# Moving one prologue fp16 cast of the hidden tile from the scalar engine to GpSimd, with its semaphores and the order of GpSimd's prologue tail

A Trainium2 kernel in raw Bass, reviewed for correctness before it was run.

## The reference

~~~python
import numpy as np
import jax
import jax.numpy as jnp
def _softmax(x, axis=-1):
    return jax.nn.softmax(x, axis=axis)
def _gelu(x):
    return jax.nn.gelu(x, approximate=True)
def _silu(x):
    return jax.nn.silu(x)
def _sigmoid(x):
    return jax.nn.sigmoid(x)
def _layernorm(x, axis=-1, eps=1e-05):
    m = jnp.mean(x, axis=axis, keepdims=True)
    v = jnp.var(x, axis=axis, keepdims=True)
    return (x - m) / jnp.sqrt(v + eps)
def _scatter_add(tgt, idx, src, axis=0):
    return tgt.at[idx].add(src)
def _segment_sum(src, seg, n):
    return jax.ops.segment_sum(src, seg, n)
kernel_name = 'mk_seq_postln_d1_jaxref_r4_cb6094'
def setup_inputs(seed: int=0):
    np.random.seed(seed)
    _w = jnp.asarray
    def _L0_attn_setup():
        import jax, jax.numpy as jnp
        import numpy as np
        B, T, D = (4, 1024, 256)
        def _rmsnorm(y, w):
            return y * jax.lax.rsqrt(jnp.mean(y * y, axis=-1, keepdims=True) + 1e-06) * w
        key = jax.random.key(seed)
        ks = jax.random.split(key, 6)
        std = np.sqrt(2.0 / D).astype(np.float32)
        return {'x': jax.random.normal(ks[0], (B, T, D), dtype=jnp.float32), 'Wr': jax.random.normal(ks[1], (D, D), dtype=jnp.float32) * std, 'Wk': jax.random.normal(ks[2], (D, D), dtype=jnp.float32) * std, 'Wv': jax.random.normal(ks[3], (D, D), dtype=jnp.float32) * std, 'Wo': jax.random.normal(ks[4], (D, D), dtype=jnp.float32) * std, 'decay': jnp.ones((D,), dtype=jnp.float32) * 0.99, 'ln_w': jnp.ones((D,), dtype=jnp.float32)}
    _L0_attn_in = _L0_attn_setup()
    def _L0_ffn_setup():
        import jax, jax.numpy as jnp
        import numpy as np
        def _binarize(w):
            alpha = jax.lax.stop_gradient(jnp.mean(jnp.abs(w), axis=1, keepdims=True))
            bw = alpha * jnp.sign(w)
            return w + jax.lax.stop_gradient(bw - w)
        key = jax.random.key(seed)
        k1, k2, k3, k4, k5 = jax.random.split(key, 5)
        D, H = (256, 1024)
        x = jax.random.normal(k1, (64, 196, D), dtype=jnp.float32)
        w1 = jax.random.normal(k2, (H, D), dtype=jnp.float32) * 0.02
        b1 = jax.random.normal(k3, (H,), dtype=jnp.float32) * 0.02
        w2 = jax.random.normal(k4, (D, H), dtype=jnp.float32) * 0.02
        b2 = jax.random.normal(k5, (D,), dtype=jnp.float32) * 0.02
        return {'x': x, 'w1': w1, 'b1': b1, 'w2': w2, 'b2': b2}
    _L0_ffn_in = _L0_ffn_setup()
    _d = {'L0_attn_x': _L0_attn_in['x'], 'L0_attn_Wr': _L0_attn_in['Wr'], 'L0_attn_Wk': _L0_attn_in['Wk'], 'L0_attn_Wv': _L0_attn_in['Wv'], 'L0_attn_Wo': _L0_attn_in['Wo'], 'L0_attn_decay': _L0_attn_in['decay'], 'L0_attn_ln_w': _L0_attn_in['ln_w'], 'L0_ffn_w1': _L0_ffn_in['w1'], 'L0_ffn_b1': _L0_ffn_in['b1'], 'L0_ffn_w2': _L0_ffn_in['w2'], 'L0_ffn_b2': _L0_ffn_in['b2']}
    _x0 = _d['L0_attn_x']
    _d['L0_attn_x'] = jax.random.normal(jax.random.fold_in(jax.random.key(seed), 1), (8, 2048, 256), dtype=_x0.dtype)
    del _x0
    return _d
def reference(L0_attn_x, L0_attn_Wr, L0_attn_Wk, L0_attn_Wv, L0_attn_Wo, L0_attn_decay, L0_attn_ln_w, L0_ffn_w1, L0_ffn_b1, L0_ffn_w2, L0_ffn_b2):
    def _L0_attn_ref(x, Wr, Wk, Wv, Wo, decay, ln_w):
        import jax, jax.numpy as jnp
        import numpy as np
        B, T, D = (4, 1024, 256)
        def _rmsnorm(y, w):
            return y * jax.lax.rsqrt(jnp.mean(y * y, axis=-1, keepdims=True) + 1e-06) * w
        Bsz, Tlen, Dm = x.shape
        r = jax.nn.sigmoid(jnp.einsum('btd,ed->bte', x, Wr))
        k = jnp.einsum('btd,ed->bte', x, Wk)
        v = jnp.einsum('btd,ed->bte', x, Wv)
        dec = jax.nn.sigmoid(decay)
        log_decay = jnp.log(jnp.clip(dec, 1e-07))
        t = jnp.arange(Tlen, dtype=x.dtype)[:, None]
        scale = jnp.exp(t * log_decay[None, :])
        kv = k * v
        cum = jnp.cumsum(kv / jnp.clip(scale, 1e-10)[None], axis=1)
        state = cum * scale[None]
        y = _rmsnorm(r * state, ln_w)
        return jnp.einsum('btd,ed->bte', y, Wo)
    def _L0_ffn_ref(x, w1, b1, w2, b2):
        import jax, jax.numpy as jnp
        import numpy as np
        def _binarize(w):
            alpha = jax.lax.stop_gradient(jnp.mean(jnp.abs(w), axis=1, keepdims=True))
            bw = alpha * jnp.sign(w)
            return w + jax.lax.stop_gradient(bw - w)
        bw1 = _binarize(w1)
        h = jnp.einsum('bsd,hd->bsh', x, bw1) + b1
        h = jax.nn.gelu(h, approximate=False)
        bw2 = _binarize(w2)
        out = jnp.einsum('bsh,dh->bsd', h, bw2) + b2
        return out
    x = L0_attn_x
    x = _layernorm(x + _L0_attn_ref(x, L0_attn_Wr, L0_attn_Wk, L0_attn_Wv, L0_attn_Wo, L0_attn_decay, L0_attn_ln_w), axis=-1)
    x = _layernorm(x + _L0_ffn_ref(x, L0_ffn_w1, L0_ffn_b1, L0_ffn_w2, L0_ffn_b2), axis=-1)
    return x
_drawn_inputs = setup_inputs
def setup_inputs(seed=0):
    import zlib
    import numpy as np
    out = dict(_drawn_inputs(seed))
    spreads = {'L0_attn_decay': (0.9900000095367432, 0.2), 'L0_attn_ln_w': (1.0, 0.2)}
    factors = {'L0_ffn_b1': 8.0, 'L0_ffn_b2': 2.923}
    for name, (base, spread) in spreads.items():
        noise = np.random.default_rng([zlib.crc32(name.encode()), seed]).standard_normal(out[name].shape)
        drawn = base * np.exp(spread * noise) if base else spread * noise
        out[name] = jnp.asarray(drawn.astype(out[name].dtype))
    for name, factor in factors.items():
        out[name] = (out[name] * factor).astype(out[name].dtype)
    return out
~~~

## The kernel before

This version passed the check below.

Parts that the change does not touch are left out, as marked.

~~~python
import concourse.bass as bass
from concourse import mybir
from contextlib import ExitStack
P = 128
def postln_layer_kernel(nc, x, Wr, Wk, Wv, Wo, decay, ln_w, w1, b1, w2, b2, out):
    fp32, fp16, bf16 = mybir.dt.float32, mybir.dt.float16, mybir.dt.bfloat16
    ALU, ACT, AX = mybir.AluOpType, mybir.ActivationFunctionType, mybir.AxisListType
    B, T, D = x.shape
    H = w1.shape[0]
    CH = 512
    CPB = T // CH
    NCH = B * CPB
    TT = CH // P
    DC = D // P
    HC = H // P
    TOP = 16384.0
    X1S = 2048.0
    YTOP = 32768.0
    HTOP = 32768.0
    TINY_ROOT = 1e-15
    TINY = 1e-30
    EPS_RMS, EPS_LN = 1e-6, 1e-5
    CLIP_SCALE, LOG_CLIP = 1e-10, 23.025850929940457
    CLIP_DEC = 1e-7
# ... lines 25 to 27 left out
    with ctx:
        def sb(name, shape, dt=fp32):
            return ctx.enter_context(nc.sbuf_tensor(name, shape, dt))
        def sem(name):
            return ctx.enter_context(nc.semaphore(name))
# ... lines 33 to 52 left out
        x_sq = sb("x_sq", [P, TT, D], bf16)
        hid_scale = sb("hid_scale", [P, 1])
        decay_f = sb("decay_f", [P, DC, CH])
        clip_g = sb("clip_g", [P, DC, T])
# ... lines 57 to 111 left out
        x1_hi, x1_lo = x1_t[:, 0], x1_t[:, 1]
        hid = sb("hid", [P, HC, CH])
        hid_hi = sb("hid_hi", [P, HC, CH], fp16)
        hid_lo = sb("hid_lo", [P, HC, CH], fp16)
        z_st = sb("z_st", [P, TT, 6])
# ... lines 117 to 131 left out
        ps_o = ctx.enter_context(nc.psum_tensor("ps_o", [P, 2, CH], fp32))
        ps_f = ctx.enter_context(nc.psum_tensor("ps_f", [P, 2, CH], fp32))
        ps_r = ctx.enter_context(nc.psum_tensor("ps_r", [P, 3, CH], fp32))
        ps_s = ctx.enter_context(nc.psum_tensor("ps_s", [P, CH], fp32))
        f1_bank = [ps_f[:, 0, :], ps_f[:, 1, :], ps_r[:, 2, :]]
        NF = len(f1_bank)
# ... lines 138 to 141 left out
        x_bank, x_split = [ps_r[:, 1:3, :], ps_o, ps_f], [(x_hi, x_lo), (x1_hi, x1_lo), (x_hi, x_lo)]
        ps_sums = ps_s[:, 0:TT * TT]
        ps_bounds = ps_s[:, TT * TT:TT * TT + DC + 1]
        bounds_16 = bounds[:, :].bitcast(bf16)[:, 1::2]
        ps_wmax = ps_s[:, TT * TT + DC + 1:TT * TT + DC + 7]
        ps_rows = ps_s[:, P // 2:P // 2 + 2 * DC + HC]
        ps_womax = ps_f[:, 0, 0:2]
        ps_arow = ps_s[:, CH - D:CH]
        w_max_16 = w_max[:, :].bitcast(bf16)[:, 1::2]
        s_proj_in = [sem(f"proj_in_s{n}") for n in range(3)]
        s_wo_in, s_w1_in, s_w2_in = (sem(n) for n in ("wo_in_s", "w1_in_s", "w2_in_s"))
        s_rows_in, s_rows_t, s_rows, s_b2_in = (sem(n) for n in ("rows_in_s", "rows_t_s", "rows_s", "b2_in_s"))
        s_zeroed, s_ident, s_const = sem("zeroed_s"), sem("ident_s"), sem("const_s")
        s_wmax, s_wsum = sem("wmax_s"), sem("wsum_s")
        s_setup_pe, s_setup_ev, s_setup_v, s_setup_a = (sem(n) for n in ("setup_pe", "setup_ev", "setup_v", "setup_a"))
        s_sgn, s_sgn2, s_ready = sem("sgn_s"), sem("sgn2_s"), sem("weights_ready_s")
        s_w1T, s_w2T = sem("w1T_s"), sem("w2T_s")
        s_winv, s_wscl, s_proj_hi, s_alpha = sem("winv_s"), sem("wscl_s"), sem("proj_hi_s"), sem("alpha_s")
        s_clip, s_exp, s_nlog, s_excess = sem("clip_s"), sem("exp_s"), sem("neg_log_s"), sem("clip_excess_s")
        s_clip_pool = sem("clip_pool_s")
        s_lnw, s_wo_hi = sem("lnw_s"), sem("wo_hi_s")
        s_passed = [sem("passed_pool_s"), sem("passed_dve_s")]
        s_x_in = [sem(f"x_in_s{n}") for n in range(CPB)]
        s_xscl, s_xun = sem("xscl_s"), sem("xun_s")
        s_xtmp = sem("xtmp_s")
        s_tx, s_xh, s_xl, s_xt = sem("tx_s"), sem("xh_s"), sem("xl_s"), sem("xt_s")
        s_proj, s_r, s_kg, s_kvg = sem("proj_s"), sem("r_s"), sem("kg_s"), sem("kvg_s")
        s_scan, s_y, s_ysq, s_ysqs = sem("scan_s"), sem("y_s"), sem("ysq_s"), sem("ysqs_s")
        s_yq, s_yq2, s_yscl, s_yinv2, s_yh, s_yl = (sem(n) for n in (
            "yq_s", "yq2_s", "yscl_s", "yinv2_s", "yh_s", "yl_s"))
        s_bounds, s_xbounds = sem("bounds_s"), sem("xbounds_s")
        s_sums, s_root = sem("sums_s"), sem("root_s")
        s_fold, s_ypart, s_msall = sem("fold_s"), sem("ypart_s"), sem("msall_s")
        s_o, s_ms, s_rms, s_u = sem("o_s"), sem("ms_s"), sem("rms_s"), sem("u_s")
        s_ust, s_umv, s_uve, s_urstd = sem("ust_s"), sem("umv_s"), sem("uve_s"), sem("urstd_s")
        s_x1, s_t1, s_x1h, s_x1l, s_x1t = sem("x1_s"), sem("t1_s"), sem("x1h_s"), sem("x1l_s"), sem("x1t_s")
        s_hh_odd = sem("hh_odd_s")
        s_issued = sem("issued_s")
        s_f1, s_gelu, s_hh, s_hl = sem("f1_s"), sem("gelu_s"), sem("hh_s"), sem("hl_s")
        s_f2, s_zmul, s_x1b, s_zadd = sem("f2_s"), sem("zmul_s"), sem("x1b_s"), sem("zadd_s")
        s_diag, s_arow = sem("diag_s"), sem("arow_s")
        s_alpha2, s_hread, s_row = sem("alpha2_s"), sem("hidden_read_s"), sem("alpha2_row_s")
        s_xsq, s_xroot = sem("xsq_s"), sem("xroot_s")
        s_zst, s_zmv, s_zve, s_zrstd, s_zout = sem("zst_s"), sem("zmv_s"), sem("zve_s"), sem("zrstd_s"), sem("zout_s")
        s_zlast = sem("zlast_s")
        s_last_ve, s_x1h_half = sem("last_ve_s"), sem("x1h_half_s")
        s_uneg, s_ushift = sem("uneg_s"), sem("ushift_s")
        s_zneg, s_zshift = sem("zneg_s"), sem("zshift_s")
        s_stored = [sem(f"stored_s{n}") for n in range(CPB)]
        def stand_alone(eng):
            eng.sem_inc(s_passed[eng is nc.vector], 1)
        def steps_of(eng, prologue, step):
            prologue()
            with eng.Fori(0, B - 1) as b:
                for j in range(CPB):
                    step(b * CPB + j, b, j, NCH)
            for j in range(CPB):
                step((B - 1) * CPB + j, B - 1, j, CPB - j)
        def flat(t):
            return t.rearrange("p tt dc t -> p tt (dc t)")
        def banks(t):
            return t.rearrange("p a (b d) -> p (a b) d", d=D)
        def tile_groups(left):
            n = HC // 2 if left > 2 else 1
            return [slice(h, h + n) for h in range(0, HC, n)]
        POOL_TILES = [[3, 4], [2, 4, 6]]
        ACT_TILES = [[h for h in range(HC) if h not in tiles] for tiles in POOL_TILES]
        pairs = [slice(h, h + 2) for h in range(0, HC, 2)]
        block = ctx.enter_context(nc.Block())
        @block.sync
        def _(sp):
            def load(c, b, j):
                sp.dma_start(x_in[j][:, :, :], x_v[c]).then_inc(s_x_in[j], 16)
# ... lines 215 to 225 left out
            for n in range(CPB):
                sp.sem_inc(s_stored[n], 16)
            sp.sem_inc(s_zout, TT)
            sp.sem_inc(s_xt, 16)
            sp.sem_inc(s_x1t, 16)
            sp.sem_inc(s_zadd, 1)
            sp.dma_start(b2_row[:, :, :], b2.rearrange("(o n d) -> o n d", o=1, n=1).to_broadcast(
                [P, TT, D])).then_inc(s_b2_in, 16)
# ... lines 234 to 243 left out
            def step(i, b, j, left):
# ... lines 245 to 247 left out
                if left > 2:
                    sp.wait_ge(s_x1l, i + 2)
                    sp.wait_ge(s_f1, HC * i + HC)
                    sp.sem_inc(s_issued, 1)
                    transpose(x1_t, x1_st).then_inc(s_x1t, 16)
                if left > 3:
                    sp.wait_ge(s_xl, i + 4)
                    sp.wait_ge(s_proj, 6 * i + 18)
                    sp.sem_inc(s_issued, 1)
                    transpose(x_t, x_st).then_inc(s_xt, 16)
                if left == 2:
# ... lines 259 to 268 left out
        def _(pe):
            def transposes(dst, src, c, tts=range(TT)):
# ... lines 271 to 274 left out
                return last
            def TX(c, b, j, first=False, slot=0):
                if not first:
                    pe.wait_ge(s_kg, DC * c)
                    pe.wait_ge(s_kvg, DC * c)
                pe.wait_ge(s_x_in[j], 16 * b + 16)
                transposes(x_bank[slot][:, 0:DC, :], x_in[j], c).then_inc(s_tx, 1)
            def R(c, first, looped=True, ecs=range(DC), slot=0, ms=range(3)):
                if looped:
                    pe.wait_ge(s_xt, 16 * c - 16)
                pe.wait_ge(s_xh, c + 1)
                if not first:
                    pe.wait_ge(s_xl, c + 1)
                for ec in ecs:
                    for m in ms:
                        if m == 0 and (ec or slot):
                            pe.wait_ge(s_kg, DC * c + ec)
                        if m == 1 and (ec or slot):
                            pe.wait_ge(s_kvg, DC * c + ec)
                        if m == 2 and (ec or not first):
                            pe.wait_ge(s_r, DC * c + ec)
                        if m == 2 and not ec and looped:
                            pe.wait_ge(s_gelu, HC * c - 2 * HC + 6)
                        if first and not ec:
                            pe.wait_ge(s_proj_hi, m + 1)
                            if m:
                                pe.wait_ge(s_xl, c + 1)
                        n = 0
                        for w, xx in ((proj_hi, x_split[slot][0]), (proj_hi, x_split[slot][1]),
                                      (proj_lo, x_split[slot][0])):
                            if first and not ec and not m and n == DC:
                                pe.wait_ge(s_xl, c + 1)
                            if first and not ec and n == 2 * DC:
                                pe.wait_ge(s_setup_ev, m + 1)
                            for dc in range(DC):
# ... lines 310 to 318 left out
            def O(c, k, last_chunk=False):
# ... lines 320 to 323 left out
                pe.wait_ge(s_yh, c + 1)
                if k >= 2 and not last_chunk:
                    pe.wait_ge(s_zmul, 2 * c - 2)
                elif k == 1:
                    pe.wait_ge(s_u, TT)
                def high(tt):
                    for dc in range(DC):
                        for n, w in enumerate((wo_hi, wo_lo)):
                            nc.tensor.matmul(dst[:, tt, :], y_hi[:, dc, tt * P:(tt + 1) * P], w[:, dc, :],
                                             start=(dc == 0 and n == 0), stop=False)
                def low(tt):
                    for dc in range(DC):
# ... lines 336 to 346 left out
                low(3).then_inc(s_o, 1)
            def T1(c, j, first, tts=range(TT)):
                if not first:
                    pe.wait_ge(s_gelu, HC * c)
                for tt in tts:
                    pe.wait_ge(s_x1, TT * c + tt + 1)
                    last = transposes(ps_f[:, :, :], res[j], c, (tt,))
                last.then_inc(s_t1, 1)
            def F1(c, left, tiles=range(HC), moved=False, gates=2, sums_of=None):
# ... lines 356 to 359 left out
                for hc in tiles:
                    if hc == 0 and moved:
                        pe.wait_ge(s_gelu, HC * c)
                    if hc == NF - 1:
                        pe.wait_ge(s_r, DC * c + DC * min(left, gates))
                    if hc >= NF:
                        pe.wait_ge(s_gelu, HC * c + hc - NF + 1)
                    if sums_of is not None:
                        pe.wait_ge(s_yq, sums_of + 1)
                        if left > 3:
                            pe.wait_ge(s_xtmp, sums_of + 3)
                    for dc in range(DC):
                        for n, xx in enumerate((x1_hi, x1_lo)):
                            last = nc.tensor.matmul(f1_bank[hc % NF], w1T[:, hc, dc, :],
                                                    xx[:, :, dc, :], start=(dc == 0 and n == 0),
                                                    stop=(dc == DC - 1 and n == 1))
                            if dc == DC - 1 and n == 1:
                                last.then_inc(s_f1, 1)
                            if sums_of is not None and dc == DC - 1 and n == 0:
                                sum_rows(sums_of)
            def idle_products(bank, n):
# ... lines 381 to 400 left out
            def F2(c, left, pieces):
                if 0 in pieces[0][0] and pieces[0][1].start == 0:
                    pe.wait_ge(s_u, TT * c + 2 * TT)
                for tiles, hcs in pieces:
                    for hc in hcs:
                        if tiles[0] == 0:
                            pe.wait_ge(s_hl, HC * c + hc + 1)
                        for tt in tiles:
                            for n, hh in enumerate((hid_hi, hid_lo)):
                                last = nc.tensor.matmul(o_tok[:, tt, :], hh[:, hc, tt * P:(tt + 1) * P],
                                                        w2T[:, :, hc, :], start=(hc == 0 and n == 0),
                                                        stop=(hc == HC - 1 and n == 1))
                    if tiles[-1] % 2:
                        last.then_inc(s_f2, 1)
            def F2_four(c, j):
                pe.wait_ge(s_zmul, 2 * c)
                pe.wait_ge(s_u, TT * c + 2 * TT)
                def products(tts, hc):
                    pe.wait_ge(s_hl, HC * c + hc + 1)
                    for tt in tts:
                        for n, hh in enumerate((hid_hi, hid_lo)):
                            last = nc.tensor.matmul(z_bank[tt], hh[:, hc, tt * P:(tt + 1) * P], w2T[:, :, hc, :],
                                                    start=(hc == 0 and n == 0), stop=(hc == HC - 1 and n == 1))
# ... lines 424 to 527 left out
            def step(i, b, j, left):
                odd = [((1,), range(0, HC)), ((3,), range(0, HC))]
                if left > 2:
                    F2(i, left, [((0, 2), range(0, HC))] + odd)
                elif left > 1:
                    F2_four(i, j)
                else:
# ... lines 535 to 537 left out
                if left > 2:
# ... lines 539 to 546 left out
                    if left > 3:
                        R(i + 3, False)
                elif left > 1:
                    F1(i + 1, left - 1, range(2, HC))
            steps_of(pe, prologue, step)
        @block.scalar
        def _(act):
# ... lines 554 to 590 left out
            def gelu(c, tiles=range(HC)):
                for hc in tiles:
                    act.wait_ge(s_f1, HC * c + hc + 1)
                    nc.scalar.activation(hid[:, hc, :], f1_bank[hc % NF], ACT.Gelu,
                                         bias=b1c[:, hc:hc + 1],
                                         scale=f1_scale[:, hc:hc + 1]).then_inc(s_gelu, 1)
            def xsq(c, b, j, looped=False):
                act.wait_ge(s_x_in[j], 16 * b + 16)
# ... lines 599 to 611 left out
            def store(c, j):
                act.wait_ge(s_zout, TT * c + 2 * TT)
                act.sem_inc(s_issued, 1)
                act.dma_start(out_v[c], res[j][:, :, :]).then_inc(s_stored[j], 16)
            def store_first(c, j):
                act.wait_ge(s_zout, TT * c + TT + TT // 2)
                act.dma_start(out_v[c][:, 0:TT // 2], res[j][:, 0:TT // 2, :]).then_inc(s_stored[j], 16)
            def norm2(c, j, tts=range(TT), shift=z_shift, rstd=z_rstd):
                act.wait_ge(s_zshift, c + 1)
                for tt in tts:
                    nc.scalar.activation(res[j][:, tt, :], res[j][:, tt, :], ACT.Identity,
                                         bias=shift[:, tt:tt + 1], scale=rstd[:, tt:tt + 1]).then_inc(s_zout, 1)
            def hh(c, part):
                act.wait_ge(s_gelu, HC * c + part.stop)
                nc.scalar.activation(hid_hi[:, part, :], hid[:, part, :], ACT.Copy,
                                     scale=hid_scale[:, :]).then_inc(s_hh, part.stop - part.start)
            act.wait_ge(s_rows, 1)
            nc.scalar.activation(dec_c[:, 0, :], rows_c[:, 0:DC], ACT.Sigmoid).then_inc(s_setup_a, 1)
# ... lines 630 to 644 left out
            def clip_table(n):
                if n == 0:
                    act.wait_ge(s_clip, DC)
                elif n < 3:
                    act.wait_ge(s_clip_pool, DC * n)
                else:
# ... lines 651 to 681 left out
            def prologue():
# ... lines 683 to 687 left out
                xsq(1, 0, 1)
                r_gates(0, 0, (0,))
                clip_table(1)
                xh(1, 1, slot=1)
                signs(w1_in, w1_sgn, s_w1_in, s_sgn)
                ysq(0, (0,))
                r_gates(0, 0, (1,))
                wo_split_hi()
                xsq(2, 0, 2)
                ysq(0, (1,))
                r_gates(1, 1, (0,))
                clip_table(2)
                yh(0)
                xh(2, 2, slot=2)
                clip_excess(3)
                clip_table(3)
                nc.scalar.activation(warm[:, :], ones_col[:, :], ACT.Gelu)
                r_gates(1, 1, (1,))
                signs(w2_in, w2_sgn, s_w2_in, s_sgn2)
                act.wait_ge(s_ysqs, 1)
                ysq(1, (0,), y=y_second)
                xsq(3, 0, 3, looped=True)
                alphas1()
                r_gates(2, 2, (0,))
                x1h(0, 1)
                ysq(1, (1,), y=y_second)
                r_gates(2, 2, (1,))
                alphas2((0,))
                yh(1, y_second)
                act.wait_ge(s_ready, 1)
                gelu(0, range(0, 2))
                act.wait_ge(s_ready, 2)
                hh(0, pairs[0])
                gelu(0, range(2, 3))
                alphas2((1,))
                gelu(0, range(3, 4))
                hh(0, pairs[1])
                gelu(0, range(4, 6))
                hh(0, pairs[2])
                gelu(0, range(6, 8))
                hh(0, pairs[3])
                x1h_rows(1, 1)
                xh_rows(3, 3)
                take_alpha2_row()
            def second_part(i, b, j, left):
                hh(i, tile_groups(left)[1])
                r_gates(i + 2, (j + 2) % CPB, (0,))
                norm1(i + 1, b + (j + 1) // CPB, (j + 1) % CPB)
                x1h_rows(i + 1, (j + 1) % CPB)
                r_gates(i + 2, (j + 2) % CPB, (1,))
                if left > 3:
                    xh_rows(i + 3, (j + 3) % CPB)
            def step(i, b, j, left):
                if left > 2:
                    ysq(i + 2, (0,))
                    if left > 4:
                        xsq(i + 4, b + 1, j, looped=True)
                    ysq(i + 2, (1,))
                if left > 3:
                    gelu(i + 1, range(0, 3))
                    yh(i + 2)
                    gelu(i + 1, range(3, HC - 2))
                    hh(i + 1, tile_groups(left - 1)[0])
                    gelu(i + 1, range(HC - 2, HC))
                    second_part(i + 1, b + (j + 1) // CPB, (j + 1) % CPB, left - 1)
                    norm2(i, j)
                elif left > 1:
                    if left > 2:
                        gelu(i + 1, range(0, 2))
                        yh(i + 2)
                    for part in tile_groups(left - 1):
                        if part.start > 1 or left == 2:
                            gelu(i + 1, range(part.start, part.stop))
                        if part.start in ACT_TILES[left == 2]:
                            hh(i + 1, part)
                if left == 3:
                    norm1(i + 2, b + (j + 2) // CPB, (j + 2) % CPB)
# ... lines 765 to 775 left out
        def _(dve):
# ... lines 777 to 807 left out
            def scan_state(c, j, ec):
                dve.wait_ge(s_kvg, DC * c + ec + 1)
                first = state[(j + 1) % 2][:, ec, CH - 1:CH] if j % CPB else 0.0
                nc.vector.tensor_tensor_scan(state[j % 2][:, ec, :], decay_f[:, ec, :], kvg[:, ec, :], first,
                                             ALU.mult, ALU.add).then_inc(s_scan, 1)
            def scan_gate(c, j, ec, y=y):
# ... lines 814 to 831 left out
            def mean_sq(c):
# ... lines 833 to 837 left out
                nc.vector.tensor_reduce(ms[:, :], ms_all[:, :, :], AX.X, ALU.add).then_inc(s_ms, 1)
            def residual1(c, j, src=o_tok, first=False):
                dve.wait_ge(s_rms, c + 1)
                if not first:
                    dve.wait_ge(s_x1, TT * c)
                for tt in range(TT):
# ... lines 844 to 851 left out
                    nc.vector.bn_stats(u_st[:, tt, :], u[:, tt, :]).then_inc(s_ust, 1)
                dve.wait_ge(s_ust, TT * c + TT)
                stand_alone(dve)
                for tt in range(TT):
                    nc.vector.bn_aggr(u_mv[:, tt, :], u_st[:, tt, :]).then_inc(s_umv, 1)
            def norm1(c, b, j):
                dve.wait_ge(s_urstd, c + 1)
                dve.wait_ge(s_stored[j], 16 * b + 16)
                for tt in range(TT):
                    nc.vector.tensor_scalar(res[j][:, tt, :], u[:, tt, :], u_mv[:, tt, 0:1], u_rstd[:, tt:tt + 1],
                                            ALU.subtract, ALU.mult).then_inc(s_x1, 1)
            def xl_rows(c, j):
                dve.wait_ge(s_xh, c + 1)
                nc.vector.scalar_tensor_tensor(out=x_st[:, 1], in0=x_in[j][:, :, :], scalar=x_scl[:, j, 0:1],
                                               in1=x_st[:, 0], op0=ALU.mult, op1=ALU.subtract).then_inc(s_xl, 1)
            def x1l_rows(c, j):
                dve.wait_ge(s_x1h, c + 1)
                nc.vector.scalar_tensor_tensor(out=x1_st[:, 1], in0=res[j][:, :, :], scalar=X1S,
                                               in1=x1_st[:, 0], op0=ALU.mult, op1=ALU.subtract).then_inc(s_x1l, 1)
            def x1l_half(c, half):
                tts = slice(2 * half, 2 * half + 2)
                if half:
                    dve.wait_ge(s_x1h, c + 1)
                else:
                    dve.wait_ge(s_x1h_half, 1)
                last = nc.vector.scalar_tensor_tensor(out=flat(x1_lo[:, tts]), in0=banks(ps_f[:, :, :])[:, tts, :],
                                                      scalar=X1S, in1=flat(x1_hi[:, tts]), op0=ALU.mult,
                                                      op1=ALU.subtract)
                if half:
                    last.then_inc(s_x1l, 1)
            def x1l(c):
                dve.wait_ge(s_x1h, c + 1)
                nc.vector.scalar_tensor_tensor(out=flat(x1_lo), in0=banks(ps_f[:, :, :]), scalar=X1S,
                                               in1=flat(x1_hi), op0=ALU.mult,
                                               op1=ALU.subtract).then_inc(s_x1l, 1)
            def hl(c, part, tail=None, first=False):
                if first:
                    dve.wait_ge(s_hh, part.stop)
                elif tail is None:
                    dve.wait_ge(s_hh, HC * c + (HC // 2 if part.stop <= HC // 2 else HC))
                elif part.start in POOL_TILES[tail]:
                    dve.wait_ge(s_hh_odd,  len(POOL_TILES[0]) * tail + POOL_TILES[tail].index(part.start) + 1)
                else:
                    dve.wait_ge(s_hh, HC * (NCH - 2) + len(ACT_TILES[0]) * tail +
                                ACT_TILES[tail].index(part.start) + 1)
                nc.vector.scalar_tensor_tensor(out=hid_lo[:, part, :], in0=hid[:, part, :], scalar=hid_scale[:, :],
                                               in1=hid_hi[:, part, :], op0=ALU.mult,
                                               op1=ALU.subtract).then_inc(s_hl, part.stop - part.start)
            def zmul(c, halves, four=False):
                for half in halves:
                    src = (ps_r if half else ps_o)[:, 0:2, 0:D] if four else o_tok[:, 2 * half:2 * half + 2, :]
                    dve.wait_ge(s_f2, 2 * c + half + 1)
                    nc.vector.tensor_tensor(z_t[:, 2 * half:2 * half + 2, :], src, alpha2_row[:, :, :],
                                            ALU.mult).then_inc(s_zmul, 1)
            def zadd(c, j):
                dve.wait_ge(s_zmul, 2 * c + 2)
                dve.wait_ge(s_x1b, 16 * c + 16)
                nc.vector.tensor_tensor(res[j][:, :, :], z_t[:, :, :], res[j][:, :, :], ALU.add).then_inc(s_zadd, 1)
            def z_last(c, j):
                dve.wait_ge(s_x1b, 16 * c + 16)
                groups = [(slice(0, 2), ps_o[:, 0:2, 0:D]), (slice(2, 4), ps_r[:, 0:2, 0:D])]
                for n, (tts, src) in enumerate(groups):
                    dve.wait_ge(s_f2, 2 * c + tts.stop)
                    nc.vector.tensor_tensor(z_t[:, tts, :], src, alpha2_row[:, 0:tts.stop - tts.start, :],
                                            ALU.mult).then_inc(s_zmul, 1)
                    dve.wait_ge(s_zmul, 2 * c + n + 1)
                    nc.vector.tensor_tensor(res[j][:, tts, :], z_t[:, tts, :], res[j][:, tts, :],
                                            ALU.add).then_inc(s_zadd, 1)
                    dve.wait_ge(s_zadd, c + n + 2)
                    for tt in range(tts.start, tts.stop):
                        nc.vector.bn_stats(z_st[:, tt, :], res[j][:, tt, :]).then_inc(s_zst, 1)
                    dve.wait_ge(s_zst, TT * c + tts.stop)
                    if n == 0:
# ... lines 925 to 1027 left out
            def hidden_bound():
# ... lines 1029 to 1033 left out
                nc.vector.tensor_reduce(w_max[:, 5:6], hid_bound[:, 1, :], AX.X, ALU.max).then_inc(s_wmax, 1)
                nc.vector.tensor_scalar_mul(f1_scale[:, :], alpha1[:, :], 1.0 / (D * X1S)).then_inc(s_ready, 1)
            def hidden_scale():
                dve.wait_ge(s_wsum, 5)
                nc.vector.tensor_scalar_max(w_max[:, 5:6], ps_wmax[:, 5:6], TINY).then_inc(s_hread, 1)
                dve.wait_ge(s_hread, 1)
                link(nc.vector.reciprocal(w_scl[:, 5:6], w_max[:, 5:6]))
                nc.vector.tensor_scalar_mul(hid_scale[:, :], w_scl[:, 5:6], HTOP).then_inc(s_ready, 1)
            def prologue():
                dve.wait_ge(s_exp, DC)
# ... lines 1044 to 1058 left out
                kvs(1, 1, 1)
                residual1(0, 0, first=True)
                ustats(0)
                dve.wait_ge(s_exp, 3 * DC)
# ... lines 1063 to 1075 left out
                ustats(1)
                hl(0, pairs[0], first=True)
                hl(0, pairs[1], first=True)
                norm1(1, 0, 1)
                hl(0, pairs[2], first=True)
                hl(0, pairs[3], first=True)
                x1l_rows(1, 1)
                scan_gate(2, 2, 0)
                scans(2, 2, 1)
                dve.wait_ge(s_row, TT // 2)
            def first_part(i, b, j, left):
# ... lines 1087 to 1091 left out
                if left > 2:
                    ustats(i + 1)
                    kvs(i + 2, (j + 2) % CPB, 0, between=lambda: hl(i, pairs[0]))
                    for part in pairs[1:]:
                        hl(i, part)
                    x1l_rows(i + 1, (j + 1) % CPB)
# ... lines 1098 to 1112 left out
            def step(i, b, j, left):
# ... lines 1114 to 1128 left out
                if left > 3:
                    zstats(i, j)
                elif left == 1:
                    z_last(i, j)
                    norm2_last_half(i, j)
# ... lines 1134 to 1146 left out
        def _(pool):
# ... lines 1148 to 1156 left out
            def x1b(c, j, last=False):
# ... lines 1158 to 1160 left out
                else:
                    pool.wait_ge(s_zadd, c + 1)
                pool.sem_inc(s_issued, 1)
                pool.dma_start(res[j][:, :, :], b2_row[:, :, :], accum_op=ALU.add).then_inc(s_x1b, 16)
            def y_scale(c):
# ... lines 1166 to 1191 left out
            def root_u_last(c):
# ... lines 1193 to 1196 left out
                nc.gpsimd.tensor_tensor(u_shift[:, :], u_neg[:, :], u_rstd[:, :], ALU.mult).then_inc(s_ushift, 1)
            def root_u(c, shifted=False):
                pool.wait_ge(s_umv, TT * c + TT)
                stand_alone(pool)
# ... lines 1201 to 1208 left out
            def hh_odd(c, part):
                pool.wait_ge(s_gelu, HC * c + part.stop)
                nc.gpsimd.tensor_scalar(hid_hi[:, part, :], hid[:, part, :], hid_scale[:, :], 1.0, ALU.mult,
                                        ALU.mult).then_inc(s_hh_odd, 1)
            def root_z(c):
                pool.wait_ge(s_zmv, TT * c + TT)
# ... lines 1215 to 1223 left out
            def z_last(c, j):
                first = slice(0, 2)
                pool.wait_ge(s_last_ve, 1)
                nc.gpsimd.tensor_tensor(last_rstd[:, first], last_ve[:, first], neg_half[:, first],
                                        ALU.pow).then_inc(s_zrstd, 1)
                pool.wait_ge(s_zshift, c)
                nc.gpsimd.tensor_scalar(z_neg[:, first], z_mv[:, first, 0], -1.0, 1.0, ALU.mult,
                                        ALU.mult).then_inc(s_zneg, 1)
                pool.wait_ge(s_zrstd, c + 1)
                pool.wait_ge(s_zneg, c + 1)
                nc.gpsimd.tensor_tensor(last_shift[:, :], z_neg[:, first], last_rstd[:, first],
                                        ALU.mult).then_inc(s_zshift, 1)
                second = slice(2, TT)
# ... lines 1237 to 1255 left out
            pool.wait_ge(s_setup_v, 1)
            for dc in range(DC):
                nc.gpsimd.tensor_scalar(decay_f[:, dc, :], steps[:, 0:CH], 0.0, dec_c[:, 0, dc:dc + 1],
                                        ALU.mult, ALU.add)
            scales(0, 0)
            pool.wait_ge(s_fold, 2)
            nc.gpsimd.tensor_copy(fold[:, 1:TT, :], fold[:, 0:1, :].to_broadcast([P, TT - 1, P // TT]))
            pool.wait_ge(s_setup_a, 2)
            nc.gpsimd.tensor_scalar(neg_log[:, :], dec_c[:, 1, :], -1.0, 1.0, ALU.mult, ALU.mult).then_inc(s_nlog, 1)
            def clip_logs_pool(n):
                pool.wait_ge(s_setup_a, 2)
                part = slice(n * CH, (n + 1) * CH)
                for dc in range(DC):
                    nc.gpsimd.tensor_scalar(clip_g[:, dc, part], steps[:, part], dec_c[:, 1, dc:dc + 1], -LOG_CLIP,
                                            ALU.mult, ALU.min).then_inc(s_clip_pool, 1)
            clip_logs_pool(1)
            pool.wait_ge(s_winv, 1)
            unscales(0, 0)
            def prologue():
                scales(1, 1)
                unscales(1, 1)
                clip_logs_pool(2)
                ysqs(0)
                y_scale(0)
                y_unscale(0)
                scales(2, 2)
                unscales(2, 2)
                root_rms(0)
                root_u(0)
                ysqs(1)
                y_scale(1)
                y_unscale(1)
                root_rms(1)
                scales(3, 3)
                unscales(3, 3)
                diagonal()
                pool.wait_ge(s_b2_in, 16)
                x1b(0, 0)
                root_u(1, True)
            def step(i, b, j, left):
                if left == 2:
                    x1b(i + 1, (j + 1) % CPB, last=True)
                if left > 2:
                    ysqs(i + 2)
                    y_scale(i + 2)
                    y_unscale(i + 2)
                if left > 2:
                    root_rms(i + 2)
                if left in (2, 3):
                    for h in POOL_TILES[left == 2]:
                        hh_odd(i + 1, slice(h, h + 1))
                if left > 4:
                    scales(i + 4, j)
                    unscales(i + 4, j)
                if left == 3:
                    root_u_last(i + 2)
                    x1b(i + 1, (j + 1) % CPB, last=True)
                if left > 1:
                    root_z(i)
                else:
                    z_last(i, j)
                if left > 3:
                    root_u(i + 2, True)
                    x1b(i + 1, (j + 1) % CPB)
            steps_of(pool, prologue, step)
_INS = ['L0_attn_x', 'L0_attn_Wr', 'L0_attn_Wk', 'L0_attn_Wv', 'L0_attn_Wo', 'L0_attn_decay', 'L0_attn_ln_w',
        'L0_ffn_w1', 'L0_ffn_b1', 'L0_ffn_w2', 'L0_ffn_b2']
_OUTS = [((8, 2048, 256), 'float32')]
def kernel(**inputs):
    import numpy as _np
    import concourse.bacc as _bacc
    from concourse import mybir as _mybir
    from concourse.bass_utils import run_bass_kernel_spmd as _run
    nc = _bacc.Bacc("TRN2", target_bir_lowering=False, num_devices=1)
    arrays, args = {}, []
    for name in _INS:
        a = _np.ascontiguousarray(inputs[name])
        arrays[f"in_{name}_dram"] = a
        args.append(nc.dram_tensor(f"in_{name}_dram", a.shape, _mybir.dt.from_np(a.dtype), kind="ExternalInput").ap())
    for i, (shape, dtype) in enumerate(_OUTS):
        dt = _mybir.dt.from_np(_np.dtype(dtype))
        args.append(nc.dram_tensor(f"out_{i}_dram", shape, dt, kind="ExternalOutput").ap())
# ... lines 1338 to 1342 left out
~~~

## The change

The prologue's scalar-engine queue is crowded, so the fp16 high part of hidden tiles 2 and 3 of chunk 0 is now produced on GpSimd, with the same `tensor_scalar` form as `hh_odd`. A new semaphore `s_hh_pool` tells the vector engine when that cast is done. The scalar engine still adds 2 to `s_hh`, so every later absolute count stays valid. `root_u(1, True)` moves ahead of `x1b(0, 0)` so that `norm1(1)` gets its reciprocal root earlier, as the loop body already does.

~~~diff
--- before.py
+++ after.py
@@ -174,9 +174,9 @@
         s_fold, s_ypart, s_msall = sem("fold_s"), sem("ypart_s"), sem("msall_s")
         s_o, s_ms, s_rms, s_u = sem("o_s"), sem("ms_s"), sem("rms_s"), sem("u_s")
         s_ust, s_umv, s_uve, s_urstd = sem("ust_s"), sem("umv_s"), sem("uve_s"), sem("urstd_s")
         s_x1, s_t1, s_x1h, s_x1l, s_x1t = sem("x1_s"), sem("t1_s"), sem("x1h_s"), sem("x1l_s"), sem("x1t_s")
-        s_hh_odd = sem("hh_odd_s")
+        s_hh_odd, s_hh_pool = sem("hh_odd_s"), sem("hh_pool_s")
         s_issued = sem("issued_s")
         s_f1, s_gelu, s_hh, s_hl = sem("f1_s"), sem("gelu_s"), sem("hh_s"), sem("hl_s")
         s_f2, s_zmul, s_x1b, s_zadd = sem("f2_s"), sem("zmul_s"), sem("x1b_s"), sem("zadd_s")
         s_diag, s_arow = sem("diag_s"), sem("arow_s")
@@ -720,9 +720,9 @@
                 hh(0, pairs[0])
                 gelu(0, range(2, 3))
                 alphas2((1,))
                 gelu(0, range(3, 4))
-                hh(0, pairs[1])
+                act.sem_inc(s_hh, 2)
                 gelu(0, range(4, 6))
                 hh(0, pairs[2])
                 gelu(0, range(6, 8))
                 hh(0, pairs[3])
@@ -884,9 +884,11 @@
                 nc.vector.scalar_tensor_tensor(out=flat(x1_lo), in0=banks(ps_f[:, :, :]), scalar=X1S,
                                                in1=flat(x1_hi), op0=ALU.mult,
                                                op1=ALU.subtract).then_inc(s_x1l, 1)
             def hl(c, part, tail=None, first=False):
-                if first:
+                if first and part.start == 2:
+                    dve.wait_ge(s_hh_pool, 1)
+                elif first:
                     dve.wait_ge(s_hh, part.stop)
                 elif tail is None:
                     dve.wait_ge(s_hh, HC * c + (HC // 2 if part.stop <= HC // 2 else HC))
                 elif part.start in POOL_TILES[tail]:
@@ -1288,11 +1290,15 @@
                 root_rms(1)
                 scales(3, 3)
                 unscales(3, 3)
                 diagonal()
+                pool.wait_ge(s_gelu, 4)
+                pool.wait_ge(s_ready, 2)
+                nc.gpsimd.tensor_scalar(hid_hi[:, pairs[1], :], hid[:, pairs[1], :], hid_scale[:, :], 1.0, ALU.mult,
+                                        ALU.mult).then_inc(s_hh_pool, 1)
+                root_u(1, True)
                 pool.wait_ge(s_b2_in, 16)
                 x1b(0, 0)
-                root_u(1, True)
             def step(i, b, j, left):
                 if left == 2:
                     x1b(i + 1, (j + 1) % CPB, last=True)
                 if left > 2:
~~~

## The check

The check is the build for the chip, then a run in the instruction-level simulator with its race detector on. The run must end, and the outputs must be finite and agree with the reference within bounds. The ways it can end:

A. it passes
B. a data race: two accesses to the same memory (SBUF, PSUM or DRAM) that nothing orders, a PSUM bank conflict among them
C. a semaphore race: a wait that different increments can meet, or an increment or clear that is not ordered with a wait and can change what the wait sees
D. deadlock or hang: instructions wait on each other for ever, whether the build finds the cycle, the simulator stops, or the run times out
E. NaN or inf turns up in an output or on the way
F. wrong values: finite, but they differ from the reference by more than the check allows
G. a read of memory that was never written or still holds another tile's data, or an access out of bounds
H. the build refuses the kernel: no space, an operand or instruction that the hardware rules do not allow, or a check of the builder such as low-precision accumulation
I. the chip stops the program with an error

## The review, before the run

**`s_hh`, the place that deserves the least trust.** Before the change, every `s_hh` increment in chunk 0 came from a completing activation, so the increments arrived in FIFO order. Now the scalar stream is `hh(0, pairs[0])` (+2 on completion), gelu 2, `alphas2((1,))`, gelu 3, `act.sem_inc(s_hh, 2)`, gelu 4 and 5, `hh(0, pairs[2])`.

The bare `sem_inc` is sequencer work. The Trainium skill (PSUM — Partial Sum Buffer) says that the sequencer waits only for earlier instructions to be dispatched, so an increment on such an instruction is not a completion signal.

DVE runs `hl(0, pairs[0], first=True)`, which is `dve.wait_ge(s_hh, part.stop)` with `part.stop` = 2. The count starts at 0. Both the +2 of `hh(0, pairs[0])` and the +2 of the `sem_inc` can take it to 2. If the second arrives first, DVE reads `hid_hi[:, 0:2]` before the scalar engine has written it.

The next question is whether anything orders the first increment before the second.
- `hh(0, pairs[0])` follows gelu 0 and 1.
- Gelu 2 and gelu 3 wait for `s_f1` at 3 and 4. F1's tile 3 waits only for `s_gelu` ≥ 1, which is gelu 0.
- No visible wait in between observes `s_hh` or anything produced after `hh(0, pairs[0])`. `alphas2` is not shown, but it handles weight scales and has no reason to depend on the cast.
- Gelu 3 need only be dispatched, not complete, before the `sem_inc`.

In likely timing the cast finishes first, so the values would probably be right. The order is still not enforced. The kernel itself treats issue and completion as distinct on one engine: `hh` waits for its own engine's `s_gelu`, and `ustats` waits for `s_ust`.

**Other `s_hh` waits.** Pair 2 needs 6 = 2+2+2 and pair 3 needs 8, and each needs every earlier increment. Chunk 0 still totals 8, so the loop's `HC * c + ...` and the tail's `HC * (NCH - 2) + ...` remain correct. Only the wait at 2 is ambiguous.

**`s_hh_pool`.** It has one increment and one wait at 1, used only when `first and part.start == 2`. Safe.

**Pool's inputs.** `pool.wait_ge(s_gelu, 4)` covers `hid[:, 2:4]`, since gelus complete in order. `s_ready` ≥ 2 is the increment on the `hid_scale` write. Any ordering that the scalar engine held before gelu 3, such as over scratch aliases, reaches Pool through `s_gelu`.

**`hid_hi[:, 2:4]` readers and reuse.** DVE waits for `s_hh_pool`. PE's F2 waits for `s_hl`, which DVE raises after that read. Chunk 1's gelu and cast come behind F1 and F2 on PE, as they already had to for DVE's own read of `hid`. Pool's read and write are ordered transitively. Safe.

**Deadlock.** Pool now waits for gelu 3 before `root_u(1)`. Gelu 3 needs F1 tile 3, `alphas2` and `s_ready`, none of which needs `s_urstd` ≥ 2. `s_umv` ≥ 8 comes from `ustats(1)`, ahead of the `hl` calls. DVE waits for `s_hh_pool` before `norm1(1)` waits for `s_urstd`, and Pool produces them in that order. Gelus 4 to 7 do not wait for Pool. No cycle found.

**`x1b(0, 0)` after `root_u(1, True)`.** They touch different buffers, and `zadd` waits for `s_x1b` explicitly. The loop body already uses this order. Safe.

**Operands and numerics.** The operands are SBUF only, with fp32 in, fp16 out and a [P, 1] scalar, as in `hh_odd`. `HTOP` = 32768 fits fp16, and `hid_lo` takes the residual of whatever was rounded. About 115 semaphores are in use against the 256 on the core, of which some are reserved.

The doubt would be closed by the 2 counted on an activation's completion, or by a wait for `s_hh` ≥ 2 in front of the `sem_inc`. Neither is present.

Chances: A 33%, B 10%, C 50%, D 3%, E 0.5%, F 1.5%, G 0.5%, H 1%, I 0.5%.

Forecast: C.

## The result

The version failed with a semaphore race.

~~~text
SemaphoreRace: DVE (I-3172) waits for semaphore $187 hh_s >= 2, which can be met by Activation (I-2341) (incremented it to 2) and also by Activation (I-2349) (incremented it to 4): on hardware the wait may pass after either.
~~~

## The repair

A later version passed the same check. Against the failing version:

~~~diff
--- before.py
+++ after.py
@@ -715,26 +715,27 @@
                 alphas2((0,))
                 yh(1, y_second)
                 act.wait_ge(s_ready, 1)
                 gelu(0, range(0, 2))
                 act.wait_ge(s_ready, 2)
                 hh(0, pairs[0])
                 gelu(0, range(2, 3))
                 alphas2((1,))
                 gelu(0, range(3, 4))
-                act.sem_inc(s_hh, 2)
                 gelu(0, range(4, 6))
                 hh(0, pairs[2])
                 gelu(0, range(6, 8))
                 hh(0, pairs[3])
                 x1h_rows(1, 1)
                 xh_rows(3, 3)
                 take_alpha2_row()
+                act.wait_ge(s_hh, HC - 2)
+                act.sem_inc(s_hh, 2)
             def second_part(i, b, j, left):
                 hh(i, tile_groups(left)[1])
                 r_gates(i + 2, (j + 2) % CPB, (0,))
                 norm1(i + 1, b + (j + 1) // CPB, (j + 1) % CPB)
                 x1h_rows(i + 1, (j + 1) % CPB)
                 r_gates(i + 2, (j + 2) % CPB, (1,))
                 if left > 3:
                     xh_rows(i + 3, (j + 3) % CPB)
             def step(i, b, j, left):
@@ -882,19 +883,19 @@
             def x1l(c):
                 dve.wait_ge(s_x1h, c + 1)
                 nc.vector.scalar_tensor_tensor(out=flat(x1_lo), in0=banks(ps_f[:, :, :]), scalar=X1S,
                                                in1=flat(x1_hi), op0=ALU.mult,
                                                op1=ALU.subtract).then_inc(s_x1l, 1)
             def hl(c, part, tail=None, first=False):
                 if first and part.start == 2:
                     dve.wait_ge(s_hh_pool, 1)
                 elif first:
-                    dve.wait_ge(s_hh, part.stop)
+                    dve.wait_ge(s_hh, max(2, part.start))
                 elif tail is None:
                     dve.wait_ge(s_hh, HC * c + (HC // 2 if part.stop <= HC // 2 else HC))
                 elif part.start in POOL_TILES[tail]:
                     dve.wait_ge(s_hh_odd,  len(POOL_TILES[0]) * tail + POOL_TILES[tail].index(part.start) + 1)
                 else:
                     dve.wait_ge(s_hh, HC * (NCH - 2) + len(ACT_TILES[0]) * tail +
                                 ACT_TILES[tail].index(part.start) + 1)
                 nc.vector.scalar_tensor_tensor(out=hid_lo[:, part, :], in0=hid[:, part, :], scalar=hid_scale[:, :],
                                                in1=hid_hi[:, part, :], op0=ALU.mult,
~~~

## Which parts matter

Each of these was run through the same check:

- only the part of the repair at lines 724 to 724 (from `act.sem_inc(s_hh, 2)`) of the failing version: deadlocked ("DeadlockException: Deadlock detected! / simulate(): machine quiescent with 16 timeline(s) still parked — deadlock: /   core 0 I-2384: parked on DeviceAcquire { device: Engine { engine: Activation, component: WAIT_STAGE }, role: OTHER, parts: DeviceParts { mask: 65535, mode: 0 } }")
- only the part of the repair at lines 732 to 732 (from `def second_part(i, b, j, left):`) of the failing version: failed with a semaphore race, as before
- only the part of the repair at lines 891 to 891 (from `dve.wait_ge(s_hh, part.stop)`) of the failing version: failed with a semaphore race, as before
- the repair without its part at lines 724 to 724 (from `act.sem_inc(s_hh, 2)`) of the failing version: failed with a semaphore race, as before
- the repair without its part at lines 732 to 732 (from `def second_part(i, b, j, left):`) of the failing version: deadlocked ("DeadlockException: Deadlock detected! / simulate(): machine quiescent with 16 timeline(s) still parked — deadlock: /   core 0 I-2506: parked on DeviceAcquire { device: Engine { engine: Activation, component: WAIT_STAGE }, role: OTHER, parts: DeviceParts { mask: 65535, mode: 0 } }")
- the repair without its part at lines 891 to 891 (from `dve.wait_ge(s_hh, part.stop)`) of the failing version: passed the check

## Why

**The fault.** In the scalar engine's prologue, the cast of pair 1 was replaced by a bare `act.sem_inc(s_hh, 2)`. Before the change, every chunk-0 increment of `s_hh` came from a completing cast. Now two sources can supply the first 2:
- `hh(0, pairs[0])` adds 2 when its activation completes.
- `act.sem_inc(s_hh, 2)` adds 2 from the instruction stream and is attached to no activation.

DVE's `hl(0, pairs[0], first=True)` executes `dve.wait_ge(s_hh, part.stop)` with `part.stop` = 2, and the count starts at 0. In the simulated run the cast raised it to 2 and the bare increment raised it to 4. Nothing printed orders the second after the first. The gelus in between wait for `s_f1`, and F1's tile 3 needs only `s_gelu` ≥ 1. So the tool reports I-2341 and I-2349 as two increments that can each meet "hh_s >= 2".

Of the waits printed, only that one is ambiguous. In the failing version pair 2 waits for 6 and pair 3 for 8. The `sem_inc` precedes both later casts in program order, so each count needs the matching cast.

**What removes it.** Line 724 of the failing version decides. With `act.sem_inc(s_hh, 2)` deleted there, the wait at 2 can be met only by `hh(0, pairs[0])`. Every tested combination that kept the line raced as before.

The deletion alone deadlocked. The prologue then adds 2+2+2 = 6.
- DVE's `hl(0, pairs[3], first=True)` waits for 8, ahead of `x1l_rows(1, 1)` in DVE's order.
- The next `s_hh` increments on the scalar engine are chunk 1's casts, behind chunk 1's gelus, hence behind F1 of chunk 1.
- F1 needs the transpose that sync issues only after `s_x1l` ≥ 2, which `x1l_rows(1, 1)` supplies.

So DVE waits for casts that wait for DVE.

**The insertion at line 732.** `act.wait_ge(s_hh, HC - 2)` followed by `act.sem_inc(s_hh, 2)` restores chunk 0's total of 8. Without it, but with the new DVE waits, the prologue can pass at 2, 4 and 6. Later absolute counts are then 2 short: after both of chunk 1's casts the sum is 6+8 = 14, while `hl(1, ...)` for the upper tiles waits for 16. That run deadlocked. Both deadlock messages, as printed, name only a parked Activation instruction, so the exact place where each run stopped is inferred from the code.

**The change at line 891.** `max(2, part.start)` makes pairs 2 and 3 wait for 4 and 6. The repair without it passed, with waits of 6 and 8: pair 2 waits for pair 3's cast, and pair 3 for the late increment. These waits are later but sound. The line lets DVE start earlier and has no part in removing the race.

**Cure or silencing.** Lines 724 and 732 cure it. The bare increment now stands behind a wait that only three counted casts can satisfy, so it can supply nothing but the step from 6 to 8.

**Not settled.** A smaller repair, `act.wait_ge(s_hh, 2)` in front of the original `sem_inc`, follows from the same reasoning but was not run. Nor was the late `sem_inc` without its own wait. With DVE waits of 2, 4 and 6, that increment could stand in for pair 3's cast, unless a wait in the helpers not printed orders it.

## On a chip

The order is also open on a chip: the Trainium skill (PSUM — Partial Sum Buffer) says a sequencer-only increment follows dispatch of earlier engine instructions, not their completion. If it overtakes the cast, DVE can compute `hid_lo[:, 0:2]` from `hid_hi` bytes the cast has not yet written, giving wrong values. No run shown measures how often that would happen.

## The review in hindsight

The review forecast C and named the wait, both increments and the count. The deciding step was to ask who else can supply the 2: "Both the +2 of `hh(0, pairs[0])` and the +2 of the `sem_inc` can take it to 2." It then followed the instructions between the two and found that F1's tile 3 needs only gelu 0, so no visible wait observes the cast. The tool's message names the same pair.

It was also right that 6 and 8 stay unambiguous. The passing run that left line 891 alone does not test that directly, because the bare increment had moved by then.

One remark rested on no worked timing: "In likely timing the cast finishes first, so the values would probably be right." In the simulated run the cast did come first, as the counts 2 and 4 in the message show, and the remark did not alter the forecast. The first of its two suggested cures, counting the 2 on an activation's completion, is loosely stated; the second, a wait in front of the `sem_inc`, is close to what the repair does at another place.

## What to carry to other kernels

When work moves to another engine and a bare `sem_inc` stands in for its count, list every wait at or below the new total and ask whether the bare increment can meet it before the instruction the wait was written for. Program order on one engine does not order a sequencer increment after an earlier compute instruction's completion. Put a wait on all the completions counted before it in front of the bare increment, then check that this wait closes no cycle and go through the list of waits again. Do not merely delete it: later absolute counts depend on the total, and here deletion alone deadlocked.
